# A change to a kernel

A Trainium2 kernel in raw Bass. Each change is traced through the code before it is run; then its result is given, and at the end why.

## The inputs

The reference program's inputs, by name, type and shape:

~~~text
x: float32 [4, 512, 128]
cond_1024: float32 [4, 128]
ctx_768: float32 [4, 77, 96]
L0_xcond_ln1_w: float32 [128]
L0_xcond_ln1_b: float32 [128]
L0_xcond_g1_w: float32 [128, 128]
L0_xcond_g1_b: float32 [128]
L0_xcond_b1_w: float32 [128, 128]
L0_xcond_b1_b: float32 [128]
L0_xcond_ln2_w: float32 [128]
L0_xcond_ln2_b: float32 [128]
L0_xcond_g2_w: float32 [128, 128]
L0_xcond_g2_b: float32 [128]
L0_xcond_b2_w: float32 [128, 128]
L0_xcond_b2_b: float32 [128]
L0_xcond_sa_wq: float32 [128, 1024]
L0_xcond_sa_wkv: float32 [128, 2048]
L0_xcond_sa_wo: float32 [1024, 128]
L0_xcond_sa_bo: float32 [128]
L0_xcond_ca_lnc_w: float32 [96]
L0_xcond_ca_lnc_b: float32 [96]
L0_xcond_ca_wq: float32 [128, 1024]
L0_xcond_ca_wkv: float32 [96, 2048]
L0_xcond_ca_wo: float32 [1024, 128]
L0_xcond_ca_bo: float32 [128]
L0_xcond_ff_w1: float32 [128, 512]
L0_xcond_ff_b1: float32 [512]
L0_xcond_ff_w2: float32 [512, 128]
L0_xcond_ff_b2: float32 [128]
L1_xcond_adaln_w: float32 [1152, 128]
L1_xcond_adaln_b: float32 [1152]
L1_xcond_qn_w: float32 [8]
L1_xcond_qn_b: float32 [8]
L1_xcond_kn_w: float32 [8]
L1_xcond_kn_b: float32 [8]
L1_xcond_ca_in_w: float32 [384, 128]
L1_xcond_ca_in_b: float32 [384]
L1_xcond_ca_out_w: float32 [128, 128]
L1_xcond_ca_out_b: float32 [128]
L1_xcond_cond_w: float32 [128, 96]
L1_xcond_cond_b: float32 [128]
L1_xcond_w1: float32 [512, 128]
L1_xcond_w3: float32 [512, 128]
L1_xcond_w2: float32 [128, 512]
L2_xcond_n1_w: float32 [128, 256]
L2_xcond_n1_b: float32 [256]
L2_xcond_n2_w: float32 [128, 256]
L2_xcond_n2_b: float32 [256]
L2_xcond_n3_w: float32 [128, 256]
L2_xcond_n3_b: float32 [256]
L2_xcond_q1: float32 [128, 1024]
L2_xcond_k1: float32 [128, 1024]
L2_xcond_v1: float32 [128, 1024]
L2_xcond_o1_w: float32 [1024, 128]
L2_xcond_o1_b: float32 [128]
L2_xcond_q2: float32 [128, 1024]
L2_xcond_k2: float32 [96, 1024]
L2_xcond_v2: float32 [96, 1024]
L2_xcond_o2_w: float32 [1024, 128]
L2_xcond_o2_b: float32 [128]
L2_xcond_ff_w1: float32 [128, 1024]
L2_xcond_ff_b1: float32 [1024]
L2_xcond_ff_w2: float32 [512, 128]
L2_xcond_ff_b2: float32 [128]
L3_xcond_W_ada: float32 [128, 768]
L3_xcond_b_ada: float32 [768]
L3_xcond_W_qkv: float32 [128, 384]
L3_xcond_b_qkv: float32 [384]
L3_xcond_W_proj: float32 [128, 128]
L3_xcond_b_proj: float32 [128]
L3_xcond_W_ctx: float32 [96, 128]
L3_xcond_b_ctx: float32 [128]
L3_xcond_W_q: float32 [128, 128]
L3_xcond_W_k: float32 [128, 128]
L3_xcond_W_v: float32 [128, 128]
L3_xcond_W_out: float32 [128, 128]
L3_xcond_b_out: float32 [128]
L3_xcond_W_fc1: float32 [128, 512]
L3_xcond_b_fc1: float32 [512]
L3_xcond_W_fc2: float32 [512, 128]
L3_xcond_b_fc2: float32 [128]
~~~

## The kernel

This version passes the check below. Parts that the changes do not touch are left out, as marked.

~~~python
from contextlib import ExitStack
import concourse.bass as bass
import concourse.mybir as mybir
import numpy as np
F32 = mybir.dt.float32
BF16 = mybir.dt.bfloat16
ACT = mybir.ActivationFunctionType
ALU = mybir.AluOpType
AXIS_X = mybir.AxisListType.X
P = 128
B, N, D = 4, 512, 128
NC, DC = 77, 96
H = 16
QT = N // P
FF = 4 * D
FC = FF // P
SLOTS = 2
EXP_LN_SET = 6
MOD_SCALES = ["L0g1", "L0g2", "L1sc_sa", "L1sc_ca", "L1sc_ff", "L2s1", "L2s2", "L2s3",
              "L3sc_msa", "L3sc_x", "L3sc_mlp"]
MOD_REST = ["L0b1", "L0b2", "L1sh_sa", "L1sh_ca", "L1sh_ff", "L2t1", "L2t2", "L2t3",
            "L3sh_msa", "L3sh_x", "L3sh_mlp", "L1ga_sa", "L1ga_ca", "L1ga_ff"]
MOD_DERIVED = ["L0A1", "L0B1", "L0A2", "L0B2", "L1gb_ca"]
MODS = MOD_SCALES + MOD_REST + MOD_DERIVED
NM = len(MOD_SCALES) + len(MOD_REST)
MOD = {n: i for i, n in enumerate(MODS)}
LN_MODS = {(0, 0): ("L0A1", "L0B1"), (0, 1): ("L0A1", "L0B1"), (0, 2): ("L0A2", "L0B2"),
           (1, 0): ("L1sc_sa", "L1sh_sa"), (1, 1): ("L1sc_ca", "L1sh_ca"), (1, 2): ("L1sc_ff", "L1sh_ff"),
           (2, 0): ("L2s1", "L2t1"), (2, 1): ("L2s2", "L2t2"), (2, 2): ("L2s3", "L2t3"),
           (3, 0): ("L3sc_msa", "L3sh_msa"), (3, 1): ("L3sc_x", "L3sh_x"), (3, 2): ("L3sc_mlp", "L3sh_mlp")}
LN_EPS = ["eps5", "eps6", "eps5", "eps6"]
VECS = (["eps5", "eps6", "lw1", "lb1", "lw2", "lb2", "cw", "cb", "L1cond_b", "L3b_ctx", "L1bo_ca",
# ... lines 33 to 37 left out
VEC = {n: i for i, n in enumerate(VECS)}
KEPT = [("avg", P), ("avg8", P), ("dsel", P), ("ones", 64), ("rope_c", N), ("rope_s", N),
# ... lines 40 to 47 left out
def offsets(pieces):
    at, out = 0, {}
    for name, n in pieces:
        out[name] = (at, n)
        at += n
    return out, at
KEPT_AT, KEPT_N = offsets(KEPT)
FIRST_N = KEPT_AT["L0ff1"][0]
WIDE_AT, WIDE_N = offsets(WIDE0)
WIDE2_N = 4 * 1024
class Attention:
    def __init__(self, layer, cross):
        self.layer, self.cross = layer, cross
        self.wide = layer in (0, 2)
        self.dh = 64 if self.wide else 8
        self.rope = layer == 0
        self.heads = 2 if self.wide else 4
        self.groups = H // self.heads
        self.keys = NC if cross else N
        self.tiles = [NC] if cross else [P] * QT
        self.scale = float(self.dh) ** -0.5
        self.name = f"L{layer}{'c' if cross else 's'}"
        self.vcols = H * (64 if self.wide else 32)
ATTENTIONS = [Attention(layer, cross) for layer in range(4) for cross in (False, True)]
class Group:
    def __init__(self, n, a, s, g):
        self.n, self.a, self.s, self.g = n, a, s, g
        self.region = self.half = self.small = self.before = self.start = self.fresh = self.first_user = None
    def q_tile(self, ring, j, low):
        if not self.a.wide:
            i = 4 * self.half
        elif self.a.cross:
            i = 4 * self.half + 2 * j + low
        else:
            i = 4 * j + low
        return ring[:, self.region, i, :]
    def k_tile(self, ring, small, j, low):
        if self.a.cross:
            if self.a.wide:
                return small[:, self.small, 2 * j + low, :]
            return ring[:, self.region, 4 * self.half + 1, j * NC:(j + 1) * NC]
        return ring[:, self.region, 4 * j + 2 + low if self.a.wide else 1 + j, :]
def make_groups():
    groups, region, half, start = [], 0, 0, 0
# ... lines 92 to 110 left out
class Step:
    def __init__(self, kind, a=None, s=None, G=None, j=None, t=None, c=None, ln=None, head_norm=False, layer=None,
                 part=None):
        self.kind, self.layer, self.G, self.j, self.t, self.c = kind, layer, G, j, t, c
        self.a, self.s = (G.a, G.s) if G is not None else (a, s)
        self.ln, self.head_norm, self.part = ln, head_norm, part
def dense_before(a, s):
    steps = [Step("mean", s=s, ln=(a.layer, int(a.cross))), Step("var", s=s, ln=(a.layer, int(a.cross)))]
    if a.layer == 1 and not a.cross:
        steps += [Step("mean", s=s, ln=(1, "qk"), head_norm=True), Step("var", s=s, ln=(1, "qk"), head_norm=True)]
    return steps + [Step("v", s=s, a=a, t=t, c=c) for t in range(len(a.tiles)) for c in range(a.vcols // 512)]
def feed_forward(layer, s):
    return ([Step("mean", s=s, ln=(layer, 2)), Step("var", s=s, ln=(layer, 2))]
            + [Step("up", s=s, layer=layer, c=c) for c in range(FC)] + [Step("down", s=s, layer=layer)])
def make_plan():
    groups = make_groups()
    ends = {G.n: G.start + G.a.heads * len(G.a.tiles) for G in groups}
    timed = []
    def put(time, order, step):
        timed.append((time, order, len(timed), step))
    project_at = {}
    for G in groups:
# ... lines 133 to 135 left out
        at = first - 5
# ... lines 137 to 144 left out
            for t in range(nmax):
                put(k, 1, Step("max", G=G, j=j, t=t))
                k += 1
            put(k - 1, 2, Step("shift", G=G, j=j))
        put(min(k, max(G.start - 1, k - 1)), 3, Step("rows", G=G))
        k = G.start
        for t in range(len(a.tiles)):
            for j in range(a.heads):
                put(k, 0 if G.n or k else 3.5, Step("scores", G=G, j=j, t=t))
                if j % 2:
                    put(k + 2, 2.5, Step("values", G=G, j=j - 1, t=t))
                k += 1
        put(k + 1 if a.wide else k + 2, 2.7, Step("norm", G=G))
        put(k + 3, 3, Step("out", G=G))
    for n, a in enumerate(ATTENTIONS):
        for s in range(SLOTS):
            steps = dense_before(a, s)
            own = [G for G in groups if G.a is a and G.s == s]
            if n:
                last = [G for G in groups if G.a is ATTENTIONS[n - 1] and G.s == s][-1]
                begin = ends[last.n] + 4
                if not a.cross:
                    steps = feed_forward(a.layer - 1, s) + steps
            elif s == 0:
                begin = -1000
            else:
                begin = 0
            end = project_at[own[0].n]
            spread(put, steps, begin, end)
    for s in range(SLOTS):
        last = [G for G in groups if G.a is ATTENTIONS[-1] and G.s == s][-1]
        spread(put, feed_forward(3, s), ends[last.n] + 4, ends[last.n] + 20)
    timed.sort(key=lambda x: x[:3])
    return in_order([st for _, _, _, st in timed])
def spread(put, steps, begin, end):
    ups = [n for n, st in enumerate(steps) if st.kind == "up"]
    span = max(end - begin, 1)
    for n, st in enumerate(steps):
        place = ups[0] if n in ups else n
        put(begin + int(span * place / len(steps)), 5, st)
def in_order(steps):
    done, out, waiting = set(), [], []
    def needs(st):
        if st.kind in ("mean", "project", "v"):
            a, s = st.a, st.s
            if st.kind == "project":
                return [("v", s, a.name)]
            if st.kind == "mean" and not st.head_norm:
                layer, stage = st.ln
                if stage == 0:
                    return [("down", layer - 1, s)] if layer else []
                return [("outs", s, f"L{layer}{'sc'[stage - 1]}")]
        if st.kind == "max":
            return [("project", st.G.n)]
        if st.kind == "shift":
            return [("max", st.G.n, st.j)]
        if st.kind == "rows":
            return [("shifts", st.G.n)]
        if st.kind == "scores":
            return [("rows", st.G.n)]
        if st.kind == "values":
            return [("scores", st.G.n, st.j + 1, st.t), ("v", st.s, st.a.name)]
        if st.kind == "norm":
            return [("values", st.G.n)]
        if st.kind == "out":
            return [("norm", st.G.n)]
        return []
    def gives(st):
        if st.kind == "v" and st.t == len(st.a.tiles) - 1 and st.c == st.a.vcols // 512 - 1:
            return ("v", st.s, st.a.name)
        if st.kind == "down":
            return ("down", st.layer, st.s)
        if st.kind == "out" and st.G.g == st.a.groups - 1:
            return ("outs", st.s, st.a.name)
        if st.kind == "project" and st.part == "k":
            return ("project", st.G.n)
        if st.kind == "max" and st.t == (0 if st.a.cross else QT - 1):
            return ("max", st.G.n, st.j)
        if st.kind == "shift" and st.j == st.a.heads - 1:
            return ("shifts", st.G.n)
        if st.kind == "rows":
            return ("rows", st.G.n)
        if st.kind == "scores":
            return ("scores", st.G.n, st.j, st.t)
        if st.kind == "values" and st.t == len(st.a.tiles) - 1 and st.j == st.a.heads - 2:
            return ("values", st.G.n)
        if st.kind == "norm":
            return ("norm", st.G.n)
        return None
    def lane(st):
        if st.kind in ("mean", "var", "up", "down", "v"):
            return "dense"
        return st.kind
    for st in steps:
        waiting.append(st)
        again = True
        while again:
            again, blocked, left = False, set(), []
            for x in waiting:
                if lane(x) in blocked or any(n not in done for n in needs(x)):
                    blocked.add(lane(x))
                    left.append(x)
                else:
                    out.append(x)
                    if gives(x) is not None:
                        done.add(gives(x))
                    again = True
            waiting = left
    assert not waiting
    return out
def number(plan):
    at, bank, kinds = {}, 0, {}
    for st in plan:
        a, G, kind = st.a, st.G, st.kind
        st.bank = bank
        if kind == "var":
            st.n = kinds["mean"] - 1
            at["ln", st.s, st.ln] = st.n
        else:
            st.n = kinds.get(kind, 0)
            kinds[kind] = st.n + 1
        if kind in ("mean", "var", "v", "rows", "out", "down"):
            bank += 1
        if kind == "up":
            bank += 2 if st.layer in (1, 2) else 1
        if kind == "project":
            bank += 2 if a.rope else 1
            st.clears = a.wide and st.part == "q"
            st.sets = G.fresh and st.part == "k"
            if st.clears or st.sets:
                kinds["prepared"] = kinds.get("prepared", 0) + 1
            st.prepared = kinds.get("prepared", 0)
            if a.rope:
                st.rope = kinds["rope"] = kinds.get("rope", -1) + 1
            at["project", G.n, st.part] = st
        if kind == "v":
            at["v", st.s, a.name] = st.bank
        if kind == "up":
            at["up"] = bank - 1
        if kind == "down":
            st.up = at["up"]
        if kind == "rows":
            at["rows", G.n] = st.bank
        if kind == "shift":
            at["shift", G.n, st.j] = st.n
            at["shift_n", st.n] = G
        if kind == "max":
            at["max", G.n, st.j] = st.n
        if kind == "scores":
            at["scores", G.n, st.j, st.t] = st.n
            at["scores_end", G.n] = st.n + 1
        if kind == "values":
            at["values", G.n] = st.n
        if kind == "norm":
            at["norm", G.n] = st.n
            at["norm_n", st.n] = st
            if not a.wide:
                st.narrow = kinds["narrow"] = kinds.get("narrow", -1) + 1
        assert kind != "scores" or st.n < 4 or kinds["values"] >= st.n // 2 - 1
        assert kind != "shift" or st.n < 8 or ("rows", at["shift_n", st.n - 8].n) in at
        if kind in ("mean", "out", "down"):
            st.x = at.get(("x", st.s))
        if kind in ("out", "down"):
            at["x", st.s] = st.bank
            if kind == "out":
                at["out", G.n] = st.bank
            else:
                at["down", st.layer, st.s] = st.bank
    return at
def build(nc, x_in, ctx_in, cond_in, vec_in, ident_in, mod_w_in, mod_b_in, cond_w_in, kept_in,
          self0_in, cross0_in, self2_in, cross2_in, out):
    plan = make_plan()
    at = number(plan)
    with ExitStack() as ctx:
        def sb(name, shape, dt=F32):
            return ctx.enter_context(nc.sbuf_tensor(name, shape, dt))
        def sem(name):
            return ctx.enter_context(nc.semaphore(name))
# ... lines 323 to 338 left out
        probs = sb("probs", [P, 4, N])
        heads_out, recip, unnormed = sb("heads_out", [P, 2, N]), sb("recip", [P, N]), sb("unnormed", [P, N])
        rope_a, rope_b = unnormed, sb("rope_b", [P, N])
        hidden = sb("hidden", [P, FC, N])
        general = [ctx.enter_context(nc.psum_tensor(f"general{i}", [P, N], F32)) for i in range(2)]
        max_bank = [ctx.enter_context(nc.psum_tensor(f"max_bank{i}", [P, N], F32)) for i in range(2)]
        score_bank = [ctx.enter_context(nc.psum_tensor(f"score_bank{i}", [P, N], F32)) for i in range(2)]
        value_bank = ctx.enter_context(nc.psum_tensor("value_bank", [P, N], F32))
        denom_bank = ctx.enter_context(nc.psum_tensor("denom_bank", [P, N], F32))
        def w(name, lo=0, n=None):
            first, width = KEPT_AT[name]
            return kept[:, first + lo:first + lo + (width if n is None else n)]
        def wide(a, name, lo, n):
            first = WIDE_AT[name][0] + lo
            return (wide_cross if a.cross else wide_self)[:, first:first + n]
        def v_col(name):
            return vec[:, VEC[name]:VEC[name] + 1]
        def mod(name, s):
            return cur[:, MOD[name], s:s + 1]
        def load_exp_ln():
            nc.scalar.add_instruction(mybir.InstLoadActFuncSet(
                act_func_set_id=EXP_LN_SET, name=nc.get_next_instruction_name(),
                engine=mybir.EngineType.Activation))
# ... lines 362 to 369 left out
        with nc.Block() as block:
# ... lines 371 to 387 left out
            @block.gpsimd
            def _(pool):
                nc.gpsimd.memset(shift_parts[:], 0.0).then_inc(setup_pool, 1)
                nc.gpsimd.memset(recip[:], 1.0 / DC).then_inc(setup_pool, 1)
                pool.wait_ge(setup_pool, 2)
                nc.gpsimd.memset(small[64:128, :, :, :], 0.0).then_inc(setup_pool, 1)
                pool.wait_ge(setup_pool, 3)
                nc.gpsimd.memset(small[64:66, :, 1, :], 1.0).then_inc(setup_pool, 1)
                nc.gpsimd.memset(small[96:98, :, 3, :], 1.0).then_inc(setup_pool, 1)
                pool.wait_ge(setup_pool, 5)
# ... lines 398 to 433 left out
            def _(act):
# ... lines 435 to 437 left out
                act.wait_ge(setup_vector, 12)
                nc.scalar.activation(hidden[:, 1, 0:NK4], hidden[:, 0, 0:NK4], ACT.Square).then_inc(setup_scalar, 1)
                act.wait_ge(setup_tensor, 3)
                nc.scalar.activation(hidden[:, 2, 0:NK4], general[1][:, 0:NK4], ACT.Ln,
                                     bias=v_col("eps5")).then_inc(setup_scalar, 1)
                act.wait_ge(setup_scalar, 3)
                nc.scalar.activation(hidden[:, 3, 0:NK4], hidden[:, 2, 0:NK4], ACT.Exp, scale=-0.5)\
                    .then_inc(setup_scalar, 1)
                act.wait_ge(setup_tensor, 4)
                nc.scalar.activation(ctx_all[:, 2, :], max_bank[0][:, 0:NK4], ACT.Identity,
                                     bias=v_col("L1cond_b")).then_inc(setup_scalar, 1)
                nc.scalar.activation(ctx_all[:, 3, :], max_bank[1][:, 0:NK4], ACT.Identity,
                                     bias=v_col("L3b_ctx")).then_inc(setup_scalar, 1)
                act.wait_ge(setup_scalar, 6)
            @block.tensor
            def _(pe):
# ... lines 454 to 461 left out
                nc.tensor.matmul(general[1][:, 0:NK4], recip[:, 0:P], ctx_all[:, 0, :], start=True,
                                 stop=True).then_inc(setup_tensor, 1)
                pe.wait_ge(setup_scalar, 2)
                nc.tensor.matmul(general[1][:, 0:NK4], recip[0:DC, 0:P], hidden[0:DC, 1, 0:NK4], start=True,
                                 stop=True).then_inc(setup_tensor, 1)
                for i in range(2):
                    last = nc.tensor.matmul(max_bank[i][:, 0:NK4], cond_w[:, i * P:(i + 1) * P],
# ... lines 469 to 478 left out
        values_done, hi_ready, split_done = sems["values_done"], sems["hi_ready"], sems["split_done"]
        rope_sum, operands_set = sems["rope_sum"], sems["operands_set"]
        unnormed_ready, denom_filled = sems["unnormed_ready"], sems["denom_filled"]
        recip_ready, heads_ready, squares_ready = sems["recip_ready"], sems["heads_ready"], sems["squares_ready"]
# ... lines 483 to 487 left out
        def bank_at(i):
            return general[i % 2]
        def wait_bank_free(eng, i):
            if i >= 2:
                eng.wait_ge(bank_done[i % 2], i // 2)
        def wait_bank_done(eng, i):
            eng.wait_ge(bank_done[i % 2], i // 2 + 1)
        def wait_x(eng, st):
            if st.x is None:
                eng.wait_ge(x_loaded, 16 * SLOTS)
            else:
                wait_bank_done(eng, st.x)
        def source(a, s, w_):
            if w_ == "k" and a.cross:
                kind = {0: 0, 2: 1, 1: 2, 3: 3}[a.layer]
                return ctx_cur[:, kind, s * NC:(s + 1) * NC]
            if a.layer == 1 and not a.cross:
                return vs[:, s, 0 if w_ == "q" else 1, 512:1024]
            return hs[:, s, :]
        def wait_source(eng, a, s):
            eng.wait_ge(h_ready, at["ln", s, (a.layer, int(a.cross))] + 1)
            if a.layer == 1 and not a.cross:
                eng.wait_ge(h_ready, at["ln", s, (1, "qk")] + 1)
        def wait_weights(eng, a):
            if a.wide:
                eng.wait_ge({"L0s": self0_loaded, "L0c": cross0_loaded, "L2s": self2_loaded,
                             "L2c": cross2_loaded}[a.name], 16)
        def wait_ring_free(eng, G):
            if G.before is not None:
                eng.wait_ge(scores_filled, at["scores_end", G.before.n])
        def has_bias(a):
            return a.name in ("L1c", "L3s")
        def last_out(n):
            return max(at["out", G.n] for G in (st.G for st in plan if st.kind == "out") if G.a is ATTENTIONS[n])
        def wait_output_banks_free(pe, a, n):
            if n:
                old = at["norm_n", n - 1]
                if old.a.wide or a.wide:
                    pe.wait_ge(heads_ready, n)
                else:
                    pe.wait_ge(unnormed_ready, old.narrow + 1)
        def up_weights(st):
            if st.layer == 1:
                return [w("L1w1", st.c * P, P), w("L1w3", st.c * P, P)]
            if st.layer == 2:
                return [w("L2ff1", FF + st.c * P, P), w("L2ff1", st.c * P, P)]
            return [w(f"L{st.layer}ff1", st.c * P, P)]
        with nc.Fori(0, B // SLOTS) as pair:
            with nc.Block() as block:
                @block.sync
                def _(sp):
                    for s in range(SLOTS):
                        sp.dma_start(xs[:, s, :], x_in[:, bass.ds((pair * SLOTS + s) * N, N)]).then_inc(x_loaded, 16)
# ... lines 541 to 546 left out
                    for s in range(SLOTS):
                        wait_bank_done(sp, at["down", 3, s])
                        sp.dma_start(out[:, bass.ds((pair * SLOTS + s) * N, N)], xs[:, s, :]).then_inc(stored, 16)
                    sp.wait_ge(stored, 16 * SLOTS)
                    sp.wait_ge(reloaded, 2 * 16)
                @block.tensor
                def _(pe):
                    pe.wait_ge(slots_ready, 2)
                    for st in plan:
                        a = st.a
                        i = st.bank
                        if st.kind == "mean":
# ... lines 559 to 564 left out
                            nc.tensor.matmul(bank_at(i)[:], w("avg8" if st.head_norm else "avg"), src,
                                             start=True, stop=True).then_inc(bank_filled, 1)
                        elif st.kind == "var":
                            pe.wait_ge(squares_ready, st.n + 1)
                            wait_bank_free(pe, i)
                            nc.tensor.matmul(bank_at(i)[:], w("avg8" if st.head_norm else "avg"), squared[:],
                                             start=True, stop=True).then_inc(bank_filled, 1)
                        elif st.kind == "v":
                            pe.wait_ge(h_ready, at["ln", st.s, (a.layer, int(a.cross))] + 1)
                            wait_weights(pe, a)
                            wait_bank_free(pe, i)
# ... lines 576 to 599 left out
                        elif st.kind == "max":
                            G, j = st.G, st.j
                            if j == 0 and st.t == 0:
                                keys = at["project", G.n, "k"]
                                pe.wait_ge(split_done, keys.n + 1)
                                if keys.prepared:
                                    pe.wait_ge(operands_set, keys.prepared)
                            if st.n >= 2:
                                pe.wait_ge(max_reduced, st.n - 1)
# ... lines 609 to 618 left out
                        elif st.kind == "rows":
                            pe.wait_ge(shift_split, at["shift", st.G.n, a.heads - 1] + 1)
                            wait_bank_free(pe, i)
                            for j in range(a.heads):
# ... lines 623 to 628 left out
                        elif st.kind == "scores":
                            G, j = st.G, st.j
                            if st.t == 0 and j == 0:
                                wait_bank_done(pe, at["rows", G.n])
                            if st.n >= 2:
                                pe.wait_ge(probs_ready, st.n - 1)
# ... lines 635 to 641 left out
                        elif st.kind == "values":
                            n, nk = at["scores", st.G.n, st.j, st.t], a.tiles[st.t]
                            first, last_tile = st.t == 0, st.t == len(a.tiles) - 1
                            if first and st.j == 0:
                                if st.G.g == 0:
                                    wait_bank_done(pe, at["v", st.s, a.name])
                                wait_output_banks_free(pe, a, at["norm", st.G.n])
                            pe.wait_ge(probs_ready, n + 2)
                            pair_of = [(j, a.heads * st.G.g + j, probs[0:nk, (n + j - st.j) % 4, :])
                                       for j in (st.j, st.j + 1)]
                            width = 64 if a.wide else 32
                            for j, h, prob in pair_of:
                                last = nc.tensor.matmul(value_bank[width * j:width * (j + 1), :],
                                                        vs[0:nk, st.s, st.t, h * width:(h + 1) * width], prob,
                                                        start=first, stop=last_tile)
                            if a.wide:
                                for j, h, prob in pair_of:
                                    last = nc.tensor.matmul(denom_bank[64 * j:64 * j + 64, :], w("ones")[0:nk, :],
                                                            prob, start=first, stop=last_tile)
                            last.then_inc(values_done, 1)
                        elif st.kind == "norm" and not a.wide:
                            pe.wait_ge(unnormed_ready, st.narrow + 1)
                            if st.n >= 1:
                                pe.wait_ge(recip_ready, st.n)
                            nc.tensor.matmul(denom_bank[:], w("dsel"), unnormed[:], start=True, stop=True)\
                                .then_inc(denom_filled, 1)
                        elif st.kind == "out":
                            norm = at["norm", st.G.n]
                            pe.wait_ge(heads_ready, norm + 1)
                            wait_bank_free(pe, i)
                            g = st.G.g
                            left = wide(a, "wo", g * P, P) if a.wide else w(a.name + "_wo", g * P, P)
                            nc.tensor.matmul(bank_at(i)[:], left, heads_out[:, norm % 2, :],
                                             start=True, stop=True).then_inc(bank_filled, 1)
                        elif st.kind == "up":
                            pe.wait_ge(h_ready, at["ln", st.s, (st.layer, 2)] + 1)
# ... lines 678 to 683 left out
                        elif st.kind == "down":
                            wait_bank_free(pe, i)
                            wait_bank_done(pe, st.up)
                            name = {0: "L0ff2", 1: "L1w2", 2: "L2ff2", 3: "L3ff2"}[st.layer]
                            for c in range(FC):
# ... lines 689 to 692 left out
                def _(act):
                    chain = [0]
                    def link(ins):
                        chain[0] += 1
                        ins.then_inc(scalar_chain, 1)
                        act.wait_ge(scalar_chain, chain[0])
                    load_exp_ln()
                    act.wait_ge(slots_ready, 2)
                    for st in plan:
                        a = st.a
                        i = st.bank
                        if st.kind == "mean":
                            wait_bank_done(act, i)
                            if st.n >= 1:
                                act.wait_ge(normed_ready, st.n)
                            nc.scalar.activation(squared[:], centred[:], ACT.Square).then_inc(squares_ready, 1)
                        elif st.kind == "var":
                            act.wait_ge(bank_filled, i + 1)
                            if st.n >= 1:
                                act.wait_ge(normed_ready, st.n)
                            eps = "eps6" if st.head_norm else LN_EPS[st.ln[0]]
                            nc.scalar.activation(rstd[:], bank_at(i)[:], ACT.Ln, bias=v_col(eps))\
                                .then_inc(bank_done[i % 2], 1)
                            wait_bank_done(act, i)
                            nc.scalar.activation(rstd[:], rstd[:], ACT.Exp, scale=-0.5).then_inc(rstd_ready, 1)
                            act.wait_ge(normed_ready, st.n + 1)
                            if st.head_norm:
                                nc.scalar.activation(vs[:, st.s, 0, 512:1024], centred[:], ACT.Identity,
# ... lines 721 to 728 left out
                        elif st.kind == "v" and a.wide:
                            act.wait_ge(bank_filled, i + 1)
                            n = a.tiles[st.t]
                            nc.scalar.activation(vs[0:n, st.s, st.t, st.c * 512:(st.c + 1) * 512],
                                                 bank_at(i)[0:n, :], ACT.Identity).then_inc(bank_done[i % 2], 1)
                        elif st.kind == "project":
                            n, part = (a.keys if st.part == "k" else N), st.part
                            hi = his[:, st.n % 2, 0:n]
                            if st.n >= 2:
                                act.wait_ge(split_done, st.n - 1)
                            if a.rope:
                                act.wait_ge(rope_sum, st.rope + 1)
                                nc.scalar.activation(hi, rope_a[:, 0:n], ACT.Identity).then_inc(hi_ready, 1)
                                continue
                            act.wait_ge(bank_filled, i + 1)
                            if a.wide:
                                nc.scalar.activation(hi, bank_at(i)[:, 0:n], ACT.Identity).then_inc(hi_ready, 1)
                            else:
                                bias = v_col(f"{a.name}_b{part}m_{st.G.g}") if has_bias(a) else 0.0
                                nc.scalar.activation(hi, bank_at(i)[:, 0:n], ACT.Identity,
                                                     scale=v_col(part + "mask"), bias=bias).then_inc(hi_ready, 1)
                        elif st.kind == "rows" and a.wide:
                            act.wait_ge(bank_filled, i + 1)
                            for j in range(2):
                                last = nc.scalar.activation(st.G.q_tile(ring, j, 1)[64:128, :],
                                                            bank_at(i)[64:128, :], ACT.Identity)
                            last.then_inc(bank_done[i % 2], 1)
                        elif st.kind == "scores":
                            nk = a.tiles[st.t]
                            act.wait_ge(scores_filled, st.n + 1)
                            if st.n >= 4:
                                act.wait_ge(values_done, st.n // 2 - 1)
                            nc.scalar.activation(probs[0:nk, st.n % 4, :], score_bank[st.n % 2][0:nk, :], ACT.Exp,
                                                 scale=a.scale).then_inc(probs_ready, 1)
                        elif st.kind == "norm":
                            if st.n >= 1:
                                act.wait_ge(heads_ready, st.n)
                            act.wait_ge(values_done, at["values", st.G.n] + 1)
                            if not a.wide:
                                nc.scalar.activation(unnormed[:], value_bank[:], ACT.Identity)\
                                    .then_inc(unnormed_ready, 1)
                                act.wait_ge(denom_filled, st.narrow + 1)
                            link(nc.scalar.activation(recip[:], denom_bank[:], ACT.Ln))
                            nc.scalar.activation(recip[:], recip[:], ACT.Exp, scale=-1.0).then_inc(recip_ready, 1)
                        elif st.kind == "up":
                            func = {0: ACT.Gelu, 1: ACT.Silu, 2: ACT.Gelu, 3: ACT.Gelu_apprx_tanh}[st.layer]
                            bias = {0: f"L0ff_b1_{st.c}", 2: f"L2ff_g_{st.c}", 3: f"L3ff_b1_{st.c}"}
                            act.wait_ge(bank_filled, i + 1)
                            nc.scalar.activation(hidden[:, st.c, :], bank_at(i)[:], func,
                                                 bias=v_col(bias[st.layer]) if st.layer in bias else 0.0)\
                                .then_inc(bank_done[i % 2], 1)
                            if st.c == FC - 1:
                                load_exp_ln()
                @block.vector
                def _(dve):
                    chain = [0]
                    def link(ins):
                        chain[0] += 1
                        ins.then_inc(vector_chain, 1)
                        dve.wait_ge(vector_chain, chain[0])
# ... lines 789 to 792 left out
                    for st in plan:
# ... lines 794 to 806 left out
                        elif st.kind == "v" and not a.wide:
# ... lines 808 to 810 left out
                            nc.vector.tensor_tensor(vs[0:n, st.s, st.t, 0:512], bank_at(i)[0:n, :], bias[0:n, :],
                                                    ALU.add).then_inc(bank_done[i % 2], 1)
                        elif st.kind == "project":
                            G, part = st.G, st.part
# ... lines 815 to 817 left out
                            if a.rope:
                                if st.n >= 1:
                                    dve.wait_ge(split_done, st.n)
                                    dve.wait_ge(hi_ready, st.n)
                                    dve.wait_ge(rope_sum, st.rope)
                                for k, (product, table) in enumerate(((rope_a, "rope_c"), (rope_b, "rope_s"))):
                                    dve.wait_ge(bank_filled, i + k + 1)
# ... lines 825 to 856 left out
                            elif part == "k":
                                if st.sets:
                                    dve.wait_ge(operands_set, st.prepared)
                                for j in range(4):
                                    rows = slice(32 * j, 32 * j + 32)
# ... lines 862 to 924 left out
                def _(pool):
                    chain = [0]
                    def link(ins):
                        chain[0] += 1
                        ins.then_inc(pool_chain, 1)
                        pool.wait_ge(pool_chain, chain[0])
                    for st in plan:
# ... lines 932 to 934 left out
                        G = st.G
# ... lines 936 to 966 left out
                def _(pool):
                    for s in sems.values():
                        pool.sem_clear(s)
def rows128(m):
    return np.concatenate([m, np.zeros((P - m.shape[0], m.shape[1]), m.dtype)]) if m.shape[0] < P else m
def chunks(m):
    return m.reshape(-1, P, m.shape[1]).transpose(1, 0, 2).reshape(P, -1)
def head_blocks(m, copies):
    out = np.zeros((m.shape[0], H, 32), m.dtype)
    for c in copies:
        out[:, :, c:c + 8] = m.reshape(-1, H, 8)
    return out.reshape(m.shape[0], H * 32)
STACK = (8, 16, 24)
LOW_OF_Q, LOW_OF_K = 24, 16
def swap_pairs(m):
    return m.reshape(m.shape[0], -1, 2)[:, :, ::-1].reshape(m.shape)
def out_rows(m):
    out = np.zeros((4, 4, 32, P), m.dtype)
    out[:, :, 0:8, :] = m.reshape(4, 4, 8, P)
    return out.reshape(4, P, P).transpose(1, 0, 2).reshape(P, 4 * P)
def bias_groups(b, copies, ones=False):
    m = head_blocks(b.reshape(1, P), copies).reshape(4, P)
    if ones:
        m = m.copy()
        m.reshape(4, 4, 32)[:, :, 0:2] = 1.0
    return m
def kernel(**inputs):
    import concourse.bacc as bacc
    from concourse.bass_utils import run_bass_kernel_spmd
    I = {n: np.asarray(v) for n, v in inputs.items()}
# ... lines 997 to 1022 left out
    for n in ("qn_w", "qn_b", "kn_w", "kn_b"):
        vec[n] = np.tile(L1[n], H)
# ... lines 1025 to 1033 left out
        for i, part in enumerate("qk"):
# ... lines 1035 to 1040 left out
    def v_bias(b):
        m = head_blocks(b.reshape(1, P), (0,)).copy()
        m.reshape(H, 32)[:, 8] = 1.0
        return np.repeat(m, P, 0)
# ... lines 1045 to 1051 left out
    rope_c = np.tile(np.repeat(np.cos(ang).T, 2, 0), (2, 1)).astype(f32)
    sign = np.tile(np.array([-1.0, 1.0], f32), P // 2)[:, None]
    rope_s = (np.tile(np.repeat(np.sin(ang).T, 2, 0), (2, 1)) * sign).astype(f32)
# ... lines 1055 to 1073 left out
    def wide_weights(q, k, v, o, swapped):
        parts = [rows128(q), rows128(k), rows128(v), chunks(o)]
        if swapped:
            parts += [rows128(swap_pairs(q)), rows128(swap_pairs(k))]
        return np.concatenate(parts, 1)
# ... lines 1079 to 1092 left out
    args = [nc.dram_tensor(n, a.shape, mybir.dt.from_np(a.dtype), kind="ExternalInput").ap()
            for n, a in arrays.items()]
    out = nc.dram_tensor("out", (P, B * N), F32, kind="ExternalOutput").ap()
# ... lines 1096 to 1099 left out
~~~

## The check

Each version is built for the chip and then run in the instruction-level simulator with its race detector on. The run must end, and the outputs must be finite and agree with the reference within bounds. A version can fail by a data race, a semaphore race, a deadlock, NaN or inf, wrong values, a read of memory that it has not written, or a refusal by the build. The simulator fills memory that was never written with NaN and refuses most reads of bytes that still belong to an earlier tile. The race detector takes semaphore waits and drains, with what follows from them, as order. Queue order serves between TensorE's matmuls and transposes, except in the row-tile case below; on another engine it does not order a compute instruction's write after an earlier compute instruction's read, whatever the distance. It also counts as data races, when nothing orders them, two engines on one PSUM bank and 32-partition quadrant, reads included; two matmuls from different row tiles of one tiling mode into one bank and quadrant; and two Pool instructions in which different Q7 cores both read or both write the same 16 partitions, the cores being counted from each operand's start partition. A wait on an engine's compute instruction covers its earlier compute instructions. Most reads of SBUF or PSUM bytes last written under another tensor's name are refused, padding included.

## Change 1, to the kernel above

~~~diff
--- before.py
+++ after.py
@@ -16,6 +16,9 @@
 FC = FF // P
 SLOTS = 2
 EXP_LN_SET = 6
+GENERAL = 2
+PRICE, AHEAD, IDLE_WEIGHT = 20.0, 60, 0.3
+MODEL = [0]
 MOD_SCALES = ["L0g1", "L0g2", "L1sc_sa", "L1sc_ca", "L1sc_ff", "L2s1", "L2s2", "L2s3",
               "L3sc_msa", "L3sc_x", "L3sc_mlp"]
 MOD_REST = ["L0b1", "L0b2", "L1sh_sa", "L1sh_ca", "L1sh_ff", "L2t1", "L2t2", "L2t3",
@@ -154,6 +157,8 @@
                 if j % 2:
                     put(k + 2, 2.5, Step("values", G=G, j=j - 1, t=t))
                 k += 1
+        if not a.wide:
+            put(k + 1, 2.6, Step("copy", G=G))
         put(k + 1 if a.wide else k + 2, 2.7, Step("norm", G=G))
         put(k + 3, 3, Step("out", G=G))
     for n, a in enumerate(ATTENTIONS):
@@ -175,82 +180,229 @@
         last = [G for G in groups if G.a is ATTENTIONS[-1] and G.s == s][-1]
         spread(put, feed_forward(3, s), ends[last.n] + 4, ends[last.n] + 20)
     timed.sort(key=lambda x: x[:3])
-    return in_order([st for _, _, _, st in timed])
+    return in_order([(time, st) for time, _, _, st in timed])
 def spread(put, steps, begin, end):
     ups = [n for n, st in enumerate(steps) if st.kind == "up"]
     span = max(end - begin, 1)
     for n, st in enumerate(steps):
         place = ups[0] if n in ups else n
         put(begin + int(span * place / len(steps)), 5, st)
+def lane(st):
+    return "dense" if st.kind in ("mean", "var", "up", "down", "v") else st.kind
+SIGNAL = 130
+FP32_512, TILE64, TILE32, BF16_512 = 860, 455, 235, 216
+VECTOR, SCALAR, REDUCE, COPY = 600, 480, 600, 200
+class Clock:
+    def __init__(self):
+        self.free = dict(pe=0.0, act=0.0, dve=0.0, pool=0.0)
+        self.when = {}
+        self.banks = 0
+        self.heads = 0
+        self.count = {}
+    def get(self, *keys):
+        return max([self.when.get(k, 0.0) for k in keys] + [0.0])
+    def try_step(self, st):
+        free, new, idle = dict(self.free), {}, [0.0]
+        now = self.free["pe"]
+        banks = [self.banks]
+        a, G, kind, s = st.a, st.G, st.kind, st.s
+        def use(engine, ready, ns):
+            start = max(free[engine], ready)
+            loss = max(0.0, start - max(free[engine], now))
+            idle[0] += loss if engine == "pe" else IDLE_WEIGHT * loss
+            free[engine] = start + ns
+            return start + ns + SIGNAL
+        def get(*keys):
+            return max([new[k] if k in new else self.when.get(k, 0.0) for k in keys] + [0.0])
+        def product(ready, ns):
+            i = banks[0]
+            banks[0] += 1
+            return use("pe", max(ready, get(("bank", i - GENERAL))), ns), ("bank", i)
+        def part(ns, n):
+            return 50 + (ns - 50) * n / N
+        if kind == "mean":
+            f, b = product(get(("x", s)) if not st.head_norm else get(("h", s)), FP32_512)
+            new[b] = use("dve", max(f, get("h_last")), VECTOR)
+            new["squares"] = use("act", new[b], SCALAR)
+        elif kind == "var":
+            f, b = product(get("squares"), FP32_512)
+            new[b] = use("act", f, SCALAR + 80)
+            r = use("act", new[b], SCALAR)
+            r = use("dve", r, VECTOR)
+            new["h", s] = new["h_last"] = use("act", r, (1 + st.head_norm) * (SCALAR + 220))
+        elif kind == "v":
+            f, b = product(0 if a.cross else get(("h", s)), FP32_512)
+            new[b] = new["v", s] = use("act", f, SCALAR) if a.wide else use("dve", f, VECTOR)
+        elif kind == "project":
+            n = a.keys if st.part == "k" else N
+            ready = 0 if a.cross and st.part == "k" else get(("h", s))
+            filled = [product(ready, part(FP32_512, n)) for _ in range(1 + a.rope)]
+            if a.wide and st.part == "q" or G.fresh and st.part == "k":
+                new["prepared"] = use("pool", 0, 2 * 462)
+            if a.rope:
+                for f, b in filled:
+                    new[b] = use("dve", f, part(490, n))
+                r = use("pool", get(filled[0][1], filled[1][1]), part(1225, n))
+                r = use("act", r, part(430, n))
+                r = use("dve", r, part(490, n))
+            else:
+                f, b = filled[0]
+                r = use("act", f, part(SCALAR, n))
+                r = new[b] = use("dve", r, part(490, n))
+            new["split", G.n] = use("dve", r, 6 * part(COPY, n) if a.wide else 4 * part(COPY, n) * (st.part == "k"))
+        elif kind == "max":
+            n = self.count.get("max", 0)
+            if a.cross:
+                ns = QT * (1 + a.wide) * 35
+            else:
+                ns = (1 + a.wide) * BF16_512
+            f = use("pe", get(("split", G.n), "prepared", ("max", n - 2)), ns)
+            new["max", n] = new["maxed", G.n, st.j] = use("dve", f, part(REDUCE, QT * NC if a.cross else N))
+        elif kind == "shift":
+            r = use("dve", get(("maxed", G.n, st.j)), 72)
+            new["shift", G.n] = use("dve", r, 72)
+        elif kind == "rows":
+            f, b = product(get(("shift", G.n)), 25 * QT * a.heads)
+            new[b] = new["rows", G.n] = use("act", f, 2 * SCALAR) if a.wide else use("dve", f, VECTOR)
+        elif kind == "scores":
+            n = self.count.get("scores", 0)
+            f = use("pe", get(("rows", G.n), ("probs", n - 2)), (1 + a.wide) * BF16_512)
+            new["probs", n] = use("act", max(f, get(("values", n // 2 - 2))), SCALAR)
+        elif kind == "values":
+            n = self.count.get("values", 0)
+            f = get(("probs", 2 * n + 1), ("v", s))
+            if st.t == 0 and st.j == 0:
+                f = max(f, get("output_free"))
+            new["values", n] = new["values_last"] = use("pe", f, 4 * TILE64 if a.wide else 2 * TILE32)
+        elif kind == "copy":
+            new["output_free"] = new["unnormed"] = use("act", get("values_last", "heads_last"), SCALAR)
+        elif kind == "norm":
+            if a.wide:
+                f = get("values_last", "heads_last")
+            else:
+                f = use("pe", get("unnormed"), FP32_512)
+            f = use("act", f, SCALAR)
+            f = use("act", f, SCALAR)
+            new["heads", G.n] = new["heads_last"] = use("dve", f, VECTOR)
+            if a.wide:
+                new["output_free"] = new["heads_last"]
+        elif kind == "out":
+            f, b = product(get(("heads", G.n)), FP32_512)
+            new[b] = new["x", s] = use("dve", f, VECTOR)
+        elif kind == "up":
+            f, b = product(get(("h", s)), FP32_512)
+            new[b] = new["hidden"] = use("act", f, SCALAR + 100 + 1200 * (st.c in (0, FC - 1)))
+            if st.layer in (1, 2):
+                f, b = product(get(("h", s)), FP32_512)
+                new[b] = new["hidden"] = use("dve", f, VECTOR)
+        elif kind == "down":
+            f, b = product(get("hidden"), 4 * FP32_512)
+            new[b] = new["x", s] = use("dve", f, VECTOR)
+        return idle[0], free, new, banks[0]
+    def take(self, st, tried):
+        _, self.free, new, self.banks = tried
+        self.when.update(new)
+        self.count[st.kind] = self.count.get(st.kind, 0) + 1
 def in_order(steps):
-    done, out, waiting = set(), [], []
+    done, clock = set(), Clock()
+    lanes = {}
+    for time, st in steps:
+        lanes.setdefault(lane(st), []).append((time, st))
+    lanes = {k: v[::-1] for k, v in lanes.items()}
+    counts = {}
     def needs(st):
-        if st.kind in ("mean", "project", "v"):
-            a, s = st.a, st.s
-            if st.kind == "project":
-                return [("v", s, a.name)]
-            if st.kind == "mean" and not st.head_norm:
+        G, kind = st.G, st.kind
+        n = counts.get(kind, 0)
+        if kind in ("mean", "project", "v"):
+            if kind == "project":
+                out = [("v", st.s, st.a.name)]
+                if G.before is not None:
+                    out.append(("scores", G.before.n, st.a.heads))
+                    out[-1] = ("scored", G.before.n)
+                return out
+            if kind == "mean" and not st.head_norm:
                 layer, stage = st.ln
                 if stage == 0:
-                    return [("down", layer - 1, s)] if layer else []
-                return [("outs", s, f"L{layer}{'sc'[stage - 1]}")]
-        if st.kind == "max":
-            return [("project", st.G.n)]
-        if st.kind == "shift":
-            return [("max", st.G.n, st.j)]
-        if st.kind == "rows":
-            return [("shifts", st.G.n)]
-        if st.kind == "scores":
-            return [("rows", st.G.n)]
-        if st.kind == "values":
-            return [("scores", st.G.n, st.j + 1, st.t), ("v", st.s, st.a.name)]
-        if st.kind == "norm":
-            return [("values", st.G.n)]
-        if st.kind == "out":
-            return [("norm", st.G.n)]
+                    return [("down", layer - 1, st.s)] if layer else []
+                return [("outs", st.s, f"L{layer}{'sc'[stage - 1]}")]
+        if kind == "max":
+            return [("project", G.n)]
+        if kind == "shift":
+            out = [("max", G.n, st.j)]
+            if n >= 8:
+                out.append(("rows of shift", n - 8))
+            return out
+        if kind == "rows":
+            return [("shifts", G.n)]
+        if kind == "scores":
+            return [("rows", G.n)] + ([("values n", n // 2 - 2)] if n >= 4 else [])
+        if kind == "values":
+            out = [("scores", G.n, st.j + 1, st.t), ("v", st.s, st.a.name)]
+            if st.t == 0 and st.j == 0 and G.n:
+                out.append(("free", G.n - 1))
+            return out
+        if kind == "copy":
+            return [("values", G.n)] + ([("norm", G.n - 1)] if G.n else [])
+        if kind == "norm":
+            out = [("values", G.n)] if st.a.wide else [("copied", G.n)]
+            return out + ([("out", G.n - 2)] if G.n >= 2 else [])
+        if kind == "out":
+            return [("norm", G.n)]
         return []
     def gives(st):
-        if st.kind == "v" and st.t == len(st.a.tiles) - 1 and st.c == st.a.vcols // 512 - 1:
-            return ("v", st.s, st.a.name)
-        if st.kind == "down":
-            return ("down", st.layer, st.s)
-        if st.kind == "out" and st.G.g == st.a.groups - 1:
-            return ("outs", st.s, st.a.name)
-        if st.kind == "project" and st.part == "k":
-            return ("project", st.G.n)
-        if st.kind == "max" and st.t == (0 if st.a.cross else QT - 1):
-            return ("max", st.G.n, st.j)
-        if st.kind == "shift" and st.j == st.a.heads - 1:
-            return ("shifts", st.G.n)
-        if st.kind == "rows":
-            return ("rows", st.G.n)
-        if st.kind == "scores":
-            return ("scores", st.G.n, st.j, st.t)
-        if st.kind == "values" and st.t == len(st.a.tiles) - 1 and st.j == st.a.heads - 2:
-            return ("values", st.G.n)
-        if st.kind == "norm":
-            return ("norm", st.G.n)
-        return None
-    def lane(st):
-        if st.kind in ("mean", "var", "up", "down", "v"):
-            return "dense"
-        return st.kind
-    for st in steps:
-        waiting.append(st)
-        again = True
-        while again:
-            again, blocked, left = False, set(), []
-            for x in waiting:
-                if lane(x) in blocked or any(n not in done for n in needs(x)):
-                    blocked.add(lane(x))
-                    left.append(x)
-                else:
-                    out.append(x)
-                    if gives(x) is not None:
-                        done.add(gives(x))
-                    again = True
-            waiting = left
-    assert not waiting
+        G, kind, n = st.G, st.kind, counts.get(st.kind, 0)
+        if kind == "v" and st.t == len(st.a.tiles) - 1 and st.c == st.a.vcols // 512 - 1:
+            return [("v", st.s, st.a.name)]
+        if kind == "down":
+            return [("down", st.layer, st.s)]
+        if kind == "out":
+            return [("out", G.n)] + ([("outs", st.s, st.a.name)] if G.g == st.a.groups - 1 else [])
+        if kind == "project" and st.part == "k":
+            return [("project", G.n)]
+        if kind == "max" and st.t == (0 if st.a.cross else QT - 1):
+            return [("max", G.n, st.j)]
+        if kind == "shift":
+            group_of_shift[n] = G.n
+            return [("shifts", G.n)] if st.j == st.a.heads - 1 else []
+        if kind == "rows":
+            return [("rows", G.n)] + [("rows of shift", m) for m, g in group_of_shift.items() if g == G.n]
+        if kind == "scores":
+            last = st.j == st.a.heads - 1 and st.t == len(st.a.tiles) - 1
+            return [("scores", G.n, st.j, st.t)] + ([("scored", G.n)] if last else [])
+        if kind == "values":
+            last = st.t == len(st.a.tiles) - 1 and st.j == st.a.heads - 2
+            return [("values n", n)] + ([("values", G.n)] if last else [])
+        if kind == "copy":
+            return [("copied", G.n), ("free", G.n)]
+        if kind == "norm":
+            return [("norm", G.n)] + ([("free", G.n)] if st.a.wide else [])
+        return []
+    group_of_shift, out = {}, []
+    while any(lanes.values()):
+        best = None
+        soonest = min(v[-1][0] for v in lanes.values() if v)
+        for name, queue in lanes.items():
+            if not queue:
+                continue
+            time, st = queue[-1]
+            if time > soonest + AHEAD or any(n not in done for n in needs(st)):
+                continue
+            tried = clock.try_step(st)
+            price = tried[0] + PRICE * (time - soonest)
+            if best is None or price < best[0]:
+                best = (price, name, st, tried)
+        if best is None:
+            for name, queue in lanes.items():
+                if queue and all(n in done for n in needs(queue[-1][1])):
+                    if best is None or queue[-1][0] < best[0]:
+                        best = (queue[-1][0], name, queue[-1][1], clock.try_step(queue[-1][1]))
+        _, name, st, tried = best
+        lanes[name].pop()
+        clock.take(st, tried)
+        done.update(gives(st))
+        counts[st.kind] = counts.get(st.kind, 0) + 1
+        out.append(st)
+    MODEL[0] = max(clock.free.values())
     return out
 def number(plan):
     at, bank, kinds = {}, 0, {}
@@ -298,8 +450,8 @@
         if kind == "norm":
             at["norm", G.n] = st.n
             at["norm_n", st.n] = st
-            if not a.wide:
-                st.narrow = kinds["narrow"] = kinds.get("narrow", -1) + 1
+        if kind == "copy":
+            at["copy", G.n] = st.n
         assert kind != "scores" or st.n < 4 or kinds["values"] >= st.n // 2 - 1
         assert kind != "shift" or st.n < 8 or ("rows", at["shift_n", st.n - 8].n) in at
         if kind in ("mean", "out", "down"):
@@ -525,7 +677,7 @@
                 if old.a.wide or a.wide:
                     pe.wait_ge(heads_ready, n)
                 else:
-                    pe.wait_ge(unnormed_ready, old.narrow + 1)
+                    pe.wait_ge(unnormed_ready, at["copy", old.G.n] + 1)
         def up_weights(st):
             if st.layer == 1:
                 return [w("L1w1", st.c * P, P), w("L1w3", st.c * P, P)]
@@ -660,7 +812,8 @@
                                                             prob, start=first, stop=last_tile)
                             last.then_inc(values_done, 1)
                         elif st.kind == "norm" and not a.wide:
-                            pe.wait_ge(unnormed_ready, st.narrow + 1)
+                            narrow = at["copy", st.G.n]
+                            pe.wait_ge(unnormed_ready, narrow + 1)
                             if st.n >= 1:
                                 pe.wait_ge(recip_ready, st.n)
                             nc.tensor.matmul(denom_bank[:], w("dsel"), unnormed[:], start=True, stop=True)\
@@ -760,14 +913,19 @@
                                 act.wait_ge(values_done, st.n // 2 - 1)
                             nc.scalar.activation(probs[0:nk, st.n % 4, :], score_bank[st.n % 2][0:nk, :], ACT.Exp,
                                                  scale=a.scale).then_inc(probs_ready, 1)
+                        elif st.kind == "copy":
+                            act.wait_ge(values_done, at["values", st.G.n] + 1)
+                            before = at["norm", st.G.n] - 1
+                            if before >= 0:
+                                act.wait_ge(heads_ready, before + 1)
+                            nc.scalar.activation(unnormed[:], value_bank[:], ACT.Identity).then_inc(unnormed_ready, 1)
                         elif st.kind == "norm":
                             if st.n >= 1:
                                 act.wait_ge(heads_ready, st.n)
-                            act.wait_ge(values_done, at["values", st.G.n] + 1)
-                            if not a.wide:
-                                nc.scalar.activation(unnormed[:], value_bank[:], ACT.Identity)\
-                                    .then_inc(unnormed_ready, 1)
-                                act.wait_ge(denom_filled, st.narrow + 1)
+                            if a.wide:
+                                act.wait_ge(values_done, at["values", st.G.n] + 1)
+                            else:
+                                act.wait_ge(denom_filled, at["copy", st.G.n] + 1)
                             link(nc.scalar.activation(recip[:], denom_bank[:], ACT.Ln))
                             nc.scalar.activation(recip[:], recip[:], ACT.Exp, scale=-1.0).then_inc(recip_ready, 1)
                         elif st.kind == "up":
~~~

### Trace

1. The hunks, in order.
- Constants `GENERAL`, `PRICE`, `AHEAD`, `IDLE_WEIGHT`, `MODEL`: host only.
- `make_plan` gets a `"copy"` step for each narrow group and passes times to `in_order`.
- `in_order` is replaced by a priced list scheduler with a `Clock`. It reorders steps between lanes, which touches the program order of PE, ACT and DVE, the bank numbers and the semaphore counts that follow from them.
- `number`: `st.narrow` is dropped and `at["copy", G.n]` is added.
- `wait_output_banks_free` (PE): the count on `unnormed_ready` comes from `at["copy"]`.
- PE norm: the same change of name for the count.
- ACT: the copy of `value_bank` to `unnormed` moves from norm to the copy step. A narrow norm then waits on `heads_ready` and `denom_filled`, no longer on `values_done`.
No new buffer, operand shape or memory appears.

2. Copy numbering. A narrow group n has `at["copy", n]` = 0, 1, 2, ... in the order of the copy lane. ACT increments `unnormed_ready` once per copy, so copy c brings it to c+1. PE waits for `narrow + 1` and then increments `denom_filled` once, and ACT norm waits for `at["copy"] + 1`. The counts agree if the norm lane and the copy lane run over groups in the same order. Copy time is k+1 and norm time k+2 with k growing by 4 or 16 per narrow group, so both lanes are monotone. For the first narrow group the counts are 1, 1, 1, as before.

3. Is `unnormed` overwritten while still read? Its readers are the PE dsel matmul and the DVE product of the previous narrow group. Copy of G waits `heads_ready >= before + 1` with `before = at["norm", G.n] - 1`, which is the previous norm's completion on DVE. That product follows the previous group's `recip_ready`, and therefore its denom matmul. The wait closes both reads. The last trip is the same.

4. `rope_a` is also `unnormed`. Can a layer 0 projection meet a narrow copy? Copies belong to layers 1 and 3. A layer 1 `mean` needs `("down", 0, s)`, which needs the layer 0 cross outs. Groups go through the project, scores, values and norm lanes in group order, and a layer 1 copy needs its predecessor's norm. All rope projections of both slots therefore come earlier, with `heads_ready` behind them. The next pair is behind a block boundary. This closes.

5. `value_bank` reuse, narrow to narrow. PE values of G wait `unnormed_ready >= at["copy", old] + 1`, the same count the ACT copy raises after reading the bank. The scheduler's `("free", G.n - 1)` comes from copy, so the copy is placed before those values. ACT read and PE write are in order, and no bank is shared at once. `denom_bank` is not written by narrow values. The dsel matmul of the next norm waits `recip_ready >= st.n`, behind the Ln read.

6. Wide to narrow (L0c to L1s, L2c to L3s): PE waits `heads_ready >= n`, and `free` comes from the wide norm. A wide norm has no PE instruction. No cycle.

7. Narrow to wide (L1c slot 1 to L2s slot 0). The code takes the branch `old.a.wide or a.wide`: `pe.wait_ge(heads_ready, n)`. The scheduler, however, lets these values go once `("free", G.n - 1)` is there, and for a narrow predecessor that is given by `copy`. `heads_ready` n needs the old norm, whose dsel matmul sits on PE. If the plan held [copy old, values new, norm old], PE would wait for a count that its own later matmul enables, which is a deadlock. So does the plan produce that order?

8. The times at this border, with e the end of the old group: old norm e+2, new scores e and e+1, new values e+3. The norm's price can reach 0.3 x (990 + 130 + 2210), about 1000 with ACT and DVE idle, and 20 per time unit hardly outweighs that. By price alone the values could win. What they need decides: `scores`, rows, shifts, 8 `max` steps, project, and all v of L2s slot 0. Those v stand in the dense lane behind feed-forward 1 of slot 0, which begins at `ends[...] + 4` = e-16+4 = e-12. That is mean, var, 4 up (8 products), down, mean, var, 8 v.

9. An estimate of that lane: mean to var leaves PE waiting about 1340 ns, var to up about 3000, down about 2000 for the hidden rows, the next mean about 730, then 1340 and 3000 again, about 27 us in all. The 12 left scores of L1c slot 1 cost about 480 ns each and are ready. At each such stall the dense step's price exceeds 1000, so scores, values, copies and norms of slot 1 are cheaper and fill it. The last narrow norm becomes ready early in the 27 us, and further stalls (v, split, shift, rows) follow before the new values can be ready. The gap in `needs` is real, but the bad order looks unlikely. The exact order hangs on omitted lines of `make_groups` and `make_plan`.

10. Other new orders. `probs` has 4 slots: scores n need `("values n", n // 2 - 2)`; for n = 4 this is values 0, and ACT waits `values_done >= 1`. The assert in `number` checks the same. PE scores n wait `probs_ready >= n - 1`, whose ACT instruction is earlier in the plan. The shift ring of 8 is kept by `("rows of shift", n - 8)`, equal to the assert. Norm needs `("out", G.n - 2)`, which fits `heads_out[:, norm % 2]`.

11. Projecting ahead: `("scored", G.before.n)` is required first, and `wait_ring_free` on DVE and Pool waits `scores_filled` for that group, so that wait is met by an earlier PE instruction. The general banks are numbered after the order is fixed, so fills and `bank_done` counts still alternate over two banks, and each consumer is in its own step.

12. Steps between `up` steps: formerly the four ups of a chunk shared one time; now an Exp can fall between two Gelu. The Trainium skill says that a function missing from the active table set gives garbage without fault, and that a back end pass puts a load before each activation that needs one. With that pass the values stay right and only time is lost.

13. Dense data: `squared` and `rstd` are held by `normed_ready` counts, and the rewriting of `centred` by `h_ready` counts. `hs` of a slot is rewritten only after `outs` or `down` of that slot, which follow all its readers. `hidden` is rewritten after a `bank_filled` that follows `down` on PE, where matmuls complete in program order. How far max may run ahead of shift depends on DVE lines that are left out; no printed line shows a fault.

14. Can the scheduler itself stick? Every head of a lane depends only on earlier groups, earlier dense steps or earlier steps of its own group. The fallback ignores `AHEAD`, so `best` exists. `Step.a` is None only for up, down and feed-forward mean/var, where `a` is not read in `try_step`.

15. Weighing: the riskiest new access is the copy into `unnormed`, closed by `act.wait_ge(heads_ready, before + 1)`. The one open place is the narrow-to-wide border, where a deadlock is possible only under an order that the long dense chain makes improbable. The forecast is a pass, with deadlock as the runner-up.

Verdict before the run: it passes the check (chance of passing: 67 in 100).

### Result

The version deadlocked.

~~~text
DeadlockException: Deadlock detected!
simulate(): machine quiescent with 8 timeline(s) still parked — deadlock:
  Core 0: PE waits for DVE, DVE waits for PE.
  The program has branches, so an instruction said to be still to come may never run.
  Core 0: PE is stuck at I-4618 (EventSemaphore, just before kernel.py:806): heads_ready (Sem125) is 47 and must be >= 48. DVE I-12454 (TensorTensor, kernel.py:1051) adds 1 on each pass of its loop, and DVE is stuck in that loop at I-15471; 95 more instructions would add to it.
  Core 0: DVE is stuck at I-15471 (TensorReduce, kernel.py:1033): max_filled (Sem112) is 335 and must be >= 336. PE I-293 (Matmult, kernel.py:769) adds 1 on each pass of its loop, and PE is stuck in that loop at I-4618; 639 more instructions would add to it.
  Core 0: PL is stuck at I-18453 (Memset, kernel.py:1098): scores_filled (Sem115) is 323 and must be >= 328. PE I-334 (Matmult, kernel.py:791) adds 1 on each pass of its loop, and PE is stuck in that loop at I-4618; 639 more instructions would add to it.
  Core 0: ACT is stuck at I-10573 (EventSemaphore, just before kernel.py:914): scores_filled (Sem115) is 323 and must be >= 324. PE I-334 (Matmult, kernel.py:791) adds 1 on each pass of its loop, and PE is stuck in that loop at I-4618; 639 more instructions would add to it.
  Core 0: SP is stuck at I-208 (DMACopy, kernel.py:698): bank_done0 (Sem110) is 173 and must be >= 221. ACT I-8714 (Activation, kernel.py:885) adds 1 on each pass of its loop, and AC
~~~

## Trying a fix

Step 7 found it: PE is stuck wanting `heads_ready` 48 and has 47; DVE, before that norm, wants `max_filled` 336 from a later PE matmul. A repair must make wide values need the previous `norm`, at the scheduler; the kernel's wait is needed.

~~~diff
--- before.py
+++ after.py
@@ -340,5 +340,5 @@
             out = [("scores", G.n, st.j + 1, st.t), ("v", st.s, st.a.name)]
             if st.t == 0 and st.j == 0 and G.n:
-                out.append(("free", G.n - 1))
+                out.append(("norm" if st.a.wide else "free", G.n - 1))
             return out
         if kind == "copy":
~~~

Wide values now follow the previous norm in the plan, as `pe.wait_ge(heads_ready, n)` demands; narrow values keep the early release by `copy`. The norm lane never needs the next group's values, so no scheduling cycle appears. The other printed waits name steps already in `needs` or in the same lane. The remaining risk is a hidden race in left-out lines, likely the max buffers read by shift, now that plan order has moved. Chance of passing: 76 in 100.

The patched version passed the check.

The pass confirms the added `norm` dependency in the simulator; the patched version was not run on a chip. The patch cures the fault and bars no order that could run: the kernel's wait already forbade wide values before that norm. "already in `needs` or in the same lane" is false for `wait_bank_free`, which holds because banks are numbered after ordering. The max-buffer risk was a guess. `output_free` is still set at `copy`, mispricing this border.

## Why change 1 failed

An engine's wait must be satisfiable without any work that sits behind that wait on the same engine, whether directly or through another engine's queue. The rule comes from the code, where PE, ACT, DVE and Pool follow one plan. A chip would hang too: the Trainium skill's hang page lists unsatisfiable semaphore waits as a cause. Before the change, time order protected the wait: norm at end+2, new values at end+3, and norm needed only its own values.

The trace in hindsight. Steps 7 and 8 found the exact gap, border and wait. Step 8's "What they need decides" was wrong, since the values went first all the same, and step 9 then dismissed the gap: "The gap in `needs` is real, but the bad order looks unlikely." It assumed that a ready norm is soon chosen. `try_step` prices idle time relative to the current PE clock, so with ACT and DVE idle the roughly 1000 that step 8 computed is charged again at each choice and does not decay. A rival step pays its own idle cost plus 20 per time unit ahead, so one that causes little idle time can be cheaper even at 40 units, which cost 800. Readiness was never shown to mean selection. The messages show only that norm 47 stood behind the values of group 48 and a later max; that the price caused this is inferred, as the plan is not printed. The "12 left scores" and the 27 us were also estimates with no traced order behind them. The 27 us does not add up either: the chain's 24 products at 860 ns and the six waits that step 9 names come to about 32 us.

Comparing `gives` for `copy` with `old.a.wide or a.wide` shows that nothing printed forces the norm first. Step 14 tested whether the scheduler sticks, not whether the engines do, and no printed assert in `number` covers this wait. Its list of steps without `a` is also too short, because `dense_before` builds its mean and var steps without it; that is harmless, since `try_step` does not read `a` for them. Step 15 therefore ranked a missing dependency below an optimistic timing guess.

To carry over. When the code that orders the steps changes, compare each engine wait with the dependency that licenses the step, branch by branch, mixed group types included. A wait stronger than its dependency should be counted as a possible deadlock until the order is proved in another way, as numbering the banks after ordering does for `wait_bank_free`.
